# A change to a kernel

A Trainium2 kernel in Tile for eight cores. Each change is traced through the code before it is run; then its result is given, and at the end why.

## The inputs

From the reference program:

~~~python
kernel_name = 'mk_sandwich_d1_jaxref_r4_da72ca'
_drawn_inputs = setup_float32
def setup_float32(seed: int=0):
    np.random.seed(seed)
    _w = jnp.asarray
    def _L0_attn_setup():
        import jax, jax.numpy as jnp
        import numpy as np
        DIM = 256
        DIM_HEAD = 64
        HEADS = DIM // DIM_HEAD
        B, N = (2, 512)
        LN_EPS = 1e-05
        RMS_EPS = 1e-08
        def _rmsnorm(x, gamma):
            d = x.shape[-1]
            norm = jnp.linalg.norm(x, axis=-1, keepdims=True) * d ** (-0.5)
            return x / jnp.maximum(norm, RMS_EPS) * gamma
        def _layernorm(x, gamma, beta):
            mu = jnp.mean(x, axis=-1, keepdims=True)
            var = jnp.var(x, axis=-1, keepdims=True)
            return (x - mu) * jax.lax.rsqrt(var + LN_EPS) * gamma + beta
        key = jax.random.key(0)
        ks = jax.random.split(key, 8)
        s = DIM ** (-0.5)
        return {'x': jax.random.normal(ks[0], (B, N, DIM), dtype=jnp.float32), 'ln_gamma': jnp.ones((DIM,), jnp.float32), 'ln_beta': jnp.zeros((DIM,), jnp.float32), 'q_gamma': jnp.ones((DIM_HEAD,), jnp.float32), 'k_gamma': jnp.ones((DIM_HEAD,), jnp.float32), 'w_q': jax.random.normal(ks[1], (DIM, DIM), jnp.float32) * s, 'w_k': jax.random.normal(ks[2], (DIM, DIM), jnp.float32) * s, 'w_v': jax.random.normal(ks[3], (DIM, DIM), jnp.float32) * s, 'w_o': jax.random.normal(ks[4], (DIM, DIM), jnp.float32) * s, 'b_o': jnp.zeros((DIM,), jnp.float32)}
    _L0_attn_in = _L0_attn_setup()
    def _L0_ffn_setup():
        import jax, jax.numpy as jnp
        import numpy as np
        B, S, H, E = (2, 2048, 256, 8)
        SCALE = 0.5
        key = jax.random.key(0)
        k1, k2 = jax.random.split(key)
        x = jax.random.normal(k1, (B, S, H), dtype=jnp.float32)
        gate_w = jax.random.normal(k2, (E, H), dtype=jnp.float32) * 0.02
        coeff = SCALE * (1.0 + 0.05 * jnp.arange(E, dtype=jnp.float32))
        expert_w = coeff[:, None, None] * jnp.eye(H, dtype=jnp.float32)
        return {'x': x, 'gate_w': gate_w, 'expert_w': expert_w}
    _L0_ffn_in = _L0_ffn_setup()
    _d = {'L0_attn_x': _L0_attn_in['x'], 'L0_attn_ln_gamma': _L0_attn_in['ln_gamma'], 'L0_attn_ln_beta': _L0_attn_in['ln_beta'], 'L0_attn_q_gamma': _L0_attn_in['q_gamma'], 'L0_attn_k_gamma': _L0_attn_in['k_gamma'], 'L0_attn_w_q': _L0_attn_in['w_q'], 'L0_attn_w_k': _L0_attn_in['w_k'], 'L0_attn_w_v': _L0_attn_in['w_v'], 'L0_attn_w_o': _L0_attn_in['w_o'], 'L0_attn_b_o': _L0_attn_in['b_o'], 'L0_ffn_gate_w': _L0_ffn_in['gate_w'], 'L0_ffn_expert_w': _L0_ffn_in['expert_w']}
    _x0 = _d['L0_attn_x']
    _d['L0_attn_x'] = jax.random.normal(jax.random.fold_in(jax.random.key(0), 1), (2, 2048, 256), dtype=_x0.dtype)
    del _x0
    return _d
def setup_float32(seed=0):
    import zlib
    import numpy as np
    out = dict(_drawn_inputs(seed))
    spreads = {'L0_attn_ln_gamma': (1.0, 0.2),
     'L0_attn_ln_beta': (0.0, 0.1),
     'L0_attn_q_gamma': (1.0, 0.2),
     'L0_attn_k_gamma': (1.0, 0.2),
     'L0_attn_b_o': (0.0, 0.1)}
    factors = {}
    for name, (base, spread) in spreads.items():
        noise = np.random.default_rng([zlib.crc32(name.encode()), seed]).standard_normal(out[name].shape)
        drawn = base * np.exp(spread * noise) if base else spread * noise
        out[name] = jnp.asarray(drawn.astype(out[name].dtype))
    for name, factor in factors.items():
        out[name] = (out[name] * factor).astype(out[name].dtype)
    return out
def setup_inputs():
    return {k: jnp.asarray(v).astype(jnp.bfloat16) for k, v in setup_float32(0).items()}
~~~

## The kernel

This version passes the check below.

~~~python
import numpy as np
from concourse import mybir
import concourse.bass as bass
from concourse.libnrt import (
    PhysicalAddress,
    get_dma_mask_from_physical,
    logical_to_physical_core_id,
)
F32 = mybir.dt.float32
BF = mybir.dt.bfloat16
U32 = mybir.dt.uint32
AF = mybir.ActivationFunctionType
ALU = mybir.AluOpType
POOL = mybir.EngineType.Pool
SP = mybir.EngineType.SP
P = 128
EPS = 1e-5
NT = 4
NH = 4
DH = 64
VW = NH * (DH + 1)
NE = 8
def input_shard_spec():
    return {"L0_attn_x": ("core_a", ("core_b", "hbm"), None)}
def _engines(ps, pd, taken, want):
    free = get_dma_mask_from_physical(ps, pd) & ~taken
    mine = [e for e in range(16) if free >> e & 1][:want]
    assert len(mine) == want
    return sum(1 << e for e in mine)
def _constants():
    import ml_dtypes
    gsel = np.zeros((8, 4, P))
    for j in range(4):
        for hh in range(2):
            gsel[2 * j + hh, j, hh * 64:(hh + 1) * 64] = 1.0
    b = ml_dtypes.bfloat16
    return np.eye(P).astype(b), gsel.reshape(8, -1).astype(b)
def kernel(tc, ins, outs):
    nc = tc.nc
    x = ins["L0_attn_x"]
    out = outs[0]
    from contextlib import ExitStack
    with ExitStack() as es:
        sb = es.enter_context(tc.tile_pool(name="sb", bufs=1))
        wk = es.enter_context(tc.tile_pool(name="wk", bufs=2))
        ps = es.enter_context(tc.tile_pool(name="ps", bufs=1, space=bass.MemoryType.PSUM))
        KW = 2 * 256
        VC = 2 * VW
        def kvtile(name):
            return sb.tile([P, KW + VC], BF, name=name)
        def kview(t):
            return t[:, 0:KW].rearrange("p (m k) -> p m k", m=2)
        def vview(t):
            return t[:, KW:KW + VC].rearrange("p (t h d) -> p t h d", t=2, h=NH)
        own = [kvtile(f"own{c}") for c in range(2)]
        remote = [[kvtile(f"rem{c}{i}") for i in range(3)] for c in range(2)]
        G = [sb.tile([P, 8, 256], BF, name=f"G{i}") for i in range(NT)]
        x_sb = sb.tile([P, NT, 256], BF, name="x_sb")
        wqkv = sb.tile([P, 3, 2, 256], BF, name="wqkv")
        ident_t = sb.tile([P, P], BF, name="ident")
        ident = ident_t[:]
        gsel = sb.tile([P, 4, P], BF, name="gsel")
        sel = sb.tile([P, 4, P], BF, name="sel")
        e0_t = sb.tile([P, P], BF, name="e0")
        e0 = e0_t[:]
        iota = sb.tile([P, NE, P], BF, name="iota")
        gb = sb.tile([4, P], BF, name="gb")
        gbf = sb.tile([P, 4], F32, name="gbf")
        qkg = sb.tile([8, 2, DH], BF, name="qkg")
        wo = sb.tile([P, 2, 256], BF, name="wo")
        gw = sb.tile([P, 256], BF, name="gw")
        bo = sb.tile([P, 256], BF, name="bo")
        ew = sb.tile([P, NE, 2, 256], BF, name="ew")
        eps2 = sb.tile([P, 1], F32, name="eps2")
        eps1 = sb.tile([P, 1], F32, name="eps1")
        rn = sb.tile([P, 512], BF, name="rn")
        mhalf = sb.tile([P, 4], F32, name="mhalf")
        cen = sb.tile([P, 2, 256], BF, name="cen")
        xc = sb.tile([P, NT, 256], F32, name="xc")
        xv = x[0].rearrange("(t p) f -> p t f", p=P)
        id_np, gs_np = _constants()
        id_d = nc.inline_tensor(id_np, name="ident_tab")
        gs_d = nc.inline_tensor(gs_np, name="gsel_tab")
        def wview(n):
            return ins[n].rearrange("(o p) i -> p o i", p=P)
        nc.vector.memset(rn[:], 0.0)
        nc.scalar.preload_act_table_set("natural_log_exp_and_others")
        nc.vector.memset(gsel[:], 0.0)
        nc.vector.memset(eps2[:], EPS * EPS)
        nc.vector.memset(eps1[:], EPS)
        nc.vector.memset(gw[:], 0.0)
        nc.vector.memset(bo[:], 0.0)
        nc.sync.dma_start(out=x_sb[:, 0:2, :], in_=xv[:, 0:2, :])
        nc.scalar.dma_start(out=ident, in_=id_d[:, :])
        nc.sync.dma_start(out=wqkv[:, 0], in_=wview("L0_attn_w_q"))
        nc.scalar.dma_start(out=wqkv[:, 1], in_=wview("L0_attn_w_k"))
        nc.sync.dma_start(out=x_sb[:, 2:4, :], in_=xv[:, 2:4, :])
        nc.scalar.dma_start(out=gb[0:2, :], in_=ins["L0_attn_ln_gamma"].rearrange("(i p) -> i p", p=P))
        nc.scalar.dma_start(out=gb[2:4, :], in_=ins["L0_attn_ln_beta"].rearrange("(i p) -> i p", p=P))
        nc.sync.dma_start(out=wqkv[:, 2], in_=wview("L0_attn_w_v"))
        nc.sync.dma_start(out=gsel[0:8].rearrange("p j c -> p (j c)"), in_=gs_d[:, :])
        nc.sync.dma_start(out=qkg[:, 0, :], in_=ins["L0_attn_q_gamma"].rearrange("(o d) -> o d", o=1).to_broadcast([8, DH]))
        nc.sync.dma_start(out=qkg[:, 1, :], in_=ins["L0_attn_k_gamma"].rearrange("(o d) -> o d", o=1).to_broadcast([8, DH]))
        nc.sync.dma_start(out=wo[:], in_=wview("L0_attn_w_o"))
        nc.sync.dma_start(out=gw[0:8, :], in_=ins["L0_ffn_gate_w"][:, :])
        nc.sync.dma_start(out=bo[0:1, :], in_=ins["L0_attn_b_o"].rearrange("(o d) -> o d", o=1))
        ewv = ins["L0_ffn_expert_w"].rearrange("e (o p) h -> p e o h", p=P)
        nc.sync.dma_start(out=ew[:, 0:4], in_=ewv[:, 0:4])
        nc.sync.dma_start(out=ew[:, 4:8], in_=ewv[:, 4:8])
        cc = es.enter_context(tc.collective(
            replica_groups=[list(range(8))],
            shared_outs=[t[:] for t in remote[0] + remote[1] + G],
            sems=8 + 2 * NT))
        sem_kv, sem_kvs = [cc.sems[0:2], cc.sems[2:4]], [cc.sems[4:6], cc.sems[6:8]]
        sem_g, sem_gs = cc.sems[8:8 + NT], cc.sems[8 + NT:]
        es.enter_context(tc.manual_schedule(engines={
            mybir.EngineType.PE, mybir.EngineType.Activation, mybir.EngineType.DVE, POOL}))
        nc.gpsimd.memset(mhalf[:], -0.5)
        for e in range(NE):
            nc.gpsimd.memset(iota[:, e, :], float(e))
        nc.vector.memset(sel[:], 0.0)
        self_ = sel[:].rearrange("p j c -> p (j c)")
        for hh in range(2):
            nc.vector.memset(self_[hh * 64:(hh + 1) * 64, hh:512:130], 1.0)
        nc.vector.memset(e0, 0.0)
        nc.vector.memset(e0_t[0:1, :], 1.0)
        for t in own:
            nc.vector.memset(vview(t)[:, :, :, DH:DH + 1], 1.0)
        wu = ps.tile([P, 512], F32, name="wu", tag="m", bufs=3)
        def warm(n, tag):
            w_ = ps.tile([P, 512], F32, name="wu", tag=tag, bufs=3 if tag == "m" else 1)
            for _ in range(n):
                nc.tensor.matmul(w_[:], lhsT=ident, rhs=sel[:].rearrange("p j c -> p (j c)"), start=True, stop=True)
        for _ in range(9):
            nc.tensor.matmul(wu[:], lhsT=rn[:, 0:128], rhs=rn[:], start=True, stop=True)
        def mtile(dt=F32):
            n = 512 if dt == F32 else 1024
            return ps.tile([P, n], dt, name="m", tag="m", bufs=3)
        z = sb.tile([P, NT, 256], BF, name="z")
        xnT = sb.tile([P, 2, 512], BF, name="xnT")
        qT = sb.tile([P, 2, 512], BF, name="qT")
        wqkT = sb.tile([P, 2, 512], BF, name="wqkT")
        wvT = sb.tile([P, 2, 256], BF, name="wvT")
        mv = sb.tile([P, NT, 2], F32, name="mv")
        lv = sb.tile([P, NT], F32, name="lv")
        rs = sb.tile([P, NT], F32, name="rs")
        nc.vector.memset(cen[:], -1.0 / 256)
        def stats01(c):
            for t in (2 * c, 2 * c + 1):
                st = wk.tile([P, 6], F32, name="st")
                nc.vector.bn_stats(st[:], x_sb[:, t, :])
                nc.vector.bn_aggr(mv[:, t, :], st[:])
        def rstd0(c):
            s = slice(2 * c, 2 * c + 2)
            nc.scalar.activation(lv[:, s], mv[:, s, 1], AF.Ln, scale=1.0 + EPS, bias=eps2[:])
            nc.scalar.activation(rs[:, s], lv[:, s], AF.Exp, scale=-0.5)
        def zmul(c):
            for t in (2 * c, 2 * c + 1):
                nc.vector.tensor_scalar(z[:, t, :], x_sb[:, t, :], mv[:, t, 0:1], rs[:, t:t + 1],
                                        op0=ALU.subtract, op1=ALU.mult)
        def ztrans(c):
            tp = [mtile(BF) for _ in range(2)]
            for i in range(2):
                for d in range(2):
                    nc.tensor.transpose(tp[i][:, d * 128:(d + 1) * 128],
                                        z[:, 2 * c + d, i * 128:(i + 1) * 128], ident)
            return tp
        def chunk(c):
            return slice(c * 256, (c + 1) * 256)
        def proj1(c, w):
            o = ps.tile([P, 2, 256], F32, name="proj", tag="m" if w else "O", bufs=3 if w else 1)
            for j in range(2):
                for i in range(2):
                    nc.tensor.matmul(o[:, j, :], lhsT=wqkT[:, i, (2 * w + j) * 128:(2 * w + j + 1) * 128],
                                     rhs=xnT[:, i, chunk(c)], start=(i == 0), stop=(i == 1))
            return o
        def vproj(c):
            vv = mtile()
            for d in range(2):
                for i in range(2):
                    nc.tensor.matmul(vv[:, d * 256:(d + 1) * 256],
                                     lhsT=xnT[:, i, (2 * c + d) * 128:(2 * c + d + 1) * 128], rhs=wvT[:, i, :],
                                     start=(i == 0), stop=(i == 1))
            return vv
        def vevac(c, vv, eng):
            o = vview(own[c])[:, :, :, 0:DH]
            i_ = vv[:].rearrange("p (t h d) -> p t h d", t=2, h=NH)
            if eng == "act":
                nc.scalar.copy(o, i_)
            else:
                nc.vector.tensor_copy(o, i_)
        def selmm(sq):
            ss = mtile()
            for n, j in enumerate((2, 3, 0, 1)):
                nc.tensor.matmul(ss[:, 0:256], lhsT=sel[:, j, :], rhs=sq[:, j, :], start=(n == 0), stop=(n == 3))
            return ss
        def clamp(ss):
            sc = wk.tile([8, 256], F32, name="sc")
            nc.vector.tensor_scalar(sc[:], ss[0:8, 0:256], 64.0 * 1e-16, None, op0=ALU.max)
            return sc
        def rnorm(c, sc):
            ls = wk.tile([8, 256], F32, name="ls")
            nc.scalar.activation(ls[:], sc[:], AF.Ln)
            nc.scalar.activation(rn[0:8, chunk(c)], ls[:], AF.Exp, scale=-0.5)
        def gselmm(c):
            rep = ps.tile([P, 4, 256], F32, name="rep", tag="S", bufs=2)
            for j in (2, 3, 0, 1):
                nc.tensor.matmul(rep[:, j, :], lhsT=gsel[:, j, :], rhs=rn[:, chunk(c)], start=True, stop=True)
            return rep
        sqs, qks = {}, {}
        for c_ in range(2):
            sqs[c_] = wk.tile([P, 4, 256], BF, name="sq")
            qks[c_] = wk.tile([P, 4, 256], BF, name="qks")
        def square(c, w, o):
            nc.scalar.activation(sqs[c][:, 2 * w:2 * w + 2, :], o[:], AF.Square)
        def evac(c, w, o):
            nc.vector.tensor_copy(qks[c][:, 2 * w:2 * w + 2, :], o[:])
        def mults(c, qk, rep):
            nc.vector.tensor_tensor(kview(own[c]), qk[:, 2:4, :], rep[:, 2:4, :], op=ALU.mult)
            nc.vector.tensor_tensor(qT[:, :, chunk(c)], qk[:, 0:2, :], rep[:, 0:2, :], op=ALU.mult)
        def xnevac(c, tp):
            nc.scalar.activation(xnT[:, 0, chunk(c)], tp[0][:, 0:256], AF.Identity, scale=gbf[:, 0:1], bias=gbf[:, 2:3])
            nc.vector.tensor_scalar(xnT[:, 1, chunk(c)], tp[1][:, 0:256], gbf[:, 1:2], gbf[:, 3:4],
                                    op0=ALU.mult, op1=ALU.add)
        def wtrans(ws):
            pt = ps.tile([P, 2, 2, 128], BF, name="pt", tag="S" if ws < 2 else "O", bufs=2 if ws < 2 else 1)
            for i in range(2):
                for o in range(2):
                    nc.tensor.transpose(pt[:, i, o, :], wqkv[:, ws, o, i * 128:(i + 1) * 128], ident)
            return pt
        wT4 = wqkT[:].rearrange("p i (w c) -> p i w c", w=2)
        def fold(pt):
            return pt[:].rearrange("p i o k -> p i (o k)")
        for o in range(2):
            blk = cen[:, o, o * 128:(o + 1) * 128]
            nc.vector.tensor_tensor(blk, blk, ident, op=ALU.add)
        ptk, ptq = wtrans(1), wtrans(0)
        gbp = mtile(BF)
        nc.tensor.transpose(gbp[:, 0:4], gb[:], ident_t[0:4, 0:4])
        ptv = wtrans(2)
        stats01(0)
        rstd0(0)
        nc.scalar.copy(wT4[:, :, 1, :], fold(ptk))
        nc.vector.tensor_copy(gbf[:], gbp[:, 0:4])
        zmul(0)
        tp0 = ztrans(0)
        xnevac(0, tp0)
        warm(4, "m")
        nc.vector.tensor_copy(wT4[:, :, 0, :], fold(ptq))
        stats01(1)
        nc.scalar.copy(wvT[:], fold(ptv))
        k0 = proj1(0, 1)
        square(0, 1, k0)
        q0 = proj1(0, 0)
        square(0, 0, q0)
        gq8 = sb.tile([8, DH], F32, name="gq8")
        nc.gpsimd.tensor_tensor(gq8[:], qkg[:, 0, :], qkg[:, 1, :], op=ALU.mult)
        nc.gpsimd.tensor_scalar(gq8[:], gq8[:], 8.0, None, op0=ALU.mult)
        gsq = gsel[0:8, 0:2, :].rearrange("p j (h d) -> p (j h) d", h=2)
        nc.gpsimd.tensor_tensor(gsq, gsq, gq8[:].unsqueeze(1).to_broadcast([8, 4, DH]), op=ALU.mult)
        rstd0(1)
        evac(0, 1, k0)
        warm(2, "m")
        ss0 = selmm(sqs[0])
        evac(0, 0, q0)
        sc0 = clamp(ss0)
        vv0 = vproj(0)
        rnorm(0, sc0)
        zmul(1)
        tp1 = ztrans(1)
        xnevac(1, tp1)
        rep0 = gselmm(0)
        vevac(0, vv0, "act")
        mults(0, qks[0], rep0)
        k1 = proj1(1, 1)
        q1 = proj1(1, 0)
        square(1, 1, k1)
        square(1, 0, q1)
        evac(1, 1, k1)
        evac(1, 0, q1)
        def exchange(c):
            src, dst = own[c], remote[c]
            for arm in tc.SwitchCoreId([POOL], n=256):
                lg = arm.logical
                base4 = lg - lg % 4
                me = lg % 4
                ps_ = int(arm) % 128
                def transfer(d, taken, want, sem):
                    pd = logical_to_physical_core_id(base4 + (me ^ d), arm.node_id_4, trn_type="TRN2")
                    pa = PhysicalAddress.from_phys(pd)
                    return bass.RemoteDMATransfer(
                        dma_engine_mask=_engines(ps_, pd, taken, want), srcs=[src[:]],
                        dsts=[bass.Dst(dst[d - 1][:], rid=pa.rid, pnc=pa.pnc, write_sem=sem.sem)])
                cc.remote_dma_fused([transfer(1, 0, 16, sem_kv[c][0])], local_sem=sem_kvs[c][0])
                cc.remote_dma_fused([transfer(2, 0xff00, 8, sem_kv[c][1]), transfer(3, 0x00ff, 8, sem_kv[c][1])],
                                    local_sem=sem_kvs[c][1])
            cc.wait_inc(sem_kv[c][0], 16, acquire=[dst[0][:]])
            cc.wait_inc(sem_kv[c][1], 16, acquire=[d[:] for d in dst[1:]])
        loc = own
        rem = remote[0] + remote[1]
        own0, own1, (par0, *far0), (par1, *far1) = own[0], own[1], remote[0], remote[1]
        runs = [(0, [own0, par0]), (1, [own0, par0]), (0, [own1, par1] + far0), (1, [own1, par1]),
                (0, far1), (1, far0 + far1),
                (2, [own0, own1, par0, par1] + far0 + far1), (3, [own0, own1, par0, par1] + far0 + far1)]
        steps, seen = [], {}
        for t, chunks in runs:
            left = sum(len(c) for u, c in runs if u == t) - seen.get(t, 0) - len(chunks)
            for n, kv in enumerate(chunks):
                end = None
                if n == len(chunks) - 1:
                    end = "final" if left == 0 else "add" if t in seen else "park"
                steps.append((t, kv, n == 0, end, t in seen))
            seen[t] = seen.get(t, 0) + len(chunks)
        oloc = [sb.tile([P, NH, DH + 1], F32, name=f"oloc{t}") for t in range(NT)]
        NS = len(steps)
        Sb, PPb, Ob = {}, {}, [None]
        def qk_mm(n):
            t, pair = steps[n][0:2]
            S = ps.tile([P, 2, 2, 2, 128], F32, name="S", tag="S", bufs=2)
            kt = kview(pair)
            for j in range(2):
                for m in range(2):
                    for r in range(2):
                        rows = slice(r * 64, (r + 1) * 64)
                        nc.tensor.matmul(S[:, r, j, m, :], lhsT=kt[rows, m, j * 128:(j + 1) * 128],
                                         rhs=qT[rows, m, t * 128:(t + 1) * 128], start=True, stop=True)
            Sb[n] = S
        def expo(n):
            pp = wk.tile([P, 2, 2, 2, 128], BF, name="pp", bufs=4)
            nc.scalar.activation(pp[:], Sb.pop(n)[:], AF.Exp)
            PPb[n] = pp
        def pv_mm(n):
            t, pair, first, end, parked = steps[n]
            pp = PPb.pop(n)
            if first:
                Ob[0] = ps.tile([P, 512], F32, name="O", tag="O")
            O = Ob[0]
            vt = vview(pair)
            for j in range(2):
                for h in range(NH):
                    nc.tensor.matmul(O[:, h * 65:(h + 1) * 65], lhsT=pp[:, h % 2, j, h // 2, :],
                                     rhs=vt[:, j, h, :], start=(first and j == 0 and h == 0),
                                     stop=(end is not None and j == 1 and h == 3), skip_group_check=True)
            Ov = O[:, 0:VW].rearrange("p (h d) -> p h d", h=NH)
            if end == "park":
                nc.vector.tensor_copy(oloc[t][:], Ov)
            elif end == "add":
                nc.vector.tensor_tensor(oloc[t][:], oloc[t][:], Ov, op=ALU.add)
            elif end == "final":
                g = ffn(t, O, oloc[t] if parked else None)
                bg.append([next(g) + 1, g, t])
        woT = sb.tile([P, 2, 256], BF, name="woT")
        ewT = sb.tile([P, NE, 2, 256], BF, name="ewT")
        gwT = sb.tile([P, 2, 8], BF, name="gwT")
        def prep():
            st = wk.tile([1, 6], F32, name="bst")
            nc.vector.bn_stats(st[:], bo[0:1, :])
            bmv = wk.tile([1, 2], F32, name="bmv")
            nc.vector.bn_aggr(bmv[:], st[:])
            nc.vector.tensor_scalar(bo[0:1, :], bo[0:1, :], bmv[:, 0:1], None, op0=ALU.subtract)
            tp = mtile(BF)
            for i in range(2):
                nc.tensor.transpose(tp[:, i * 128:(i + 1) * 128], gw[:, i * 128:(i + 1) * 128], ident)
            nc.vector.tensor_copy(gwT[:], tp[:, 0:256].rearrange("p (i k) -> p i k", i=2)[:, :, 0:8])
            yield 1
            tp = mtile()
            for i in range(2):
                for o in range(2):
                    nc.tensor.matmul(tp[:, i * 256:(i + 1) * 256], lhsT=wo[:, o, i * 128:(i + 1) * 128], rhs=cen[:, o, :],
                                     start=(o == 0), stop=(o == 1))
            nc.vector.tensor_copy(woT[:], tp[:].rearrange("p (i k) -> p i k", i=2))
            yield 1
            for e in range(0, NE, 2):
                tp = mtile(BF)
                for d in range(2):
                    for i in range(2):
                        for o in range(2):
                            c = (d * 4 + i * 2 + o) * 128
                            nc.tensor.transpose(tp[:, c:c + 128], ew[:, e + d, o, i * 128:(i + 1) * 128], ident)
                for d in range(2):
                    nc.vector.tensor_copy(ewT[:, e + d], tp[:, d * 512:(d + 1) * 512].rearrange("p (i k) -> p i k", i=2))
                yield 1
        done = [False]
        gaps = [[2, 1, 1, 1, 1, 0, 2, 0, 1, 1, 1, 1, 1, 0, 2],
                [2, 1, 1, 1, 1, 0, 1, 0, 1, 99] + [9] * 5,
                [2, 1, 1, 1, 1, 0, 99] + [9] * 8,
                [9] * 15]
        def ffn(t, oa, ol):
            gap = iter(gaps[t])
            def cp(o, i):
                if done[0]:
                    nc.scalar.copy(o, i)
                else:
                    nc.vector.tensor_copy(o, i)
            def rstd(src, eps, name):
                r = wk.tile([P, 1], F32, name=name + "r")
                if done[0]:
                    junk = wk.tile([P, 256], BF, name="junk")
                    ss_ = wk.tile([P, 1], F32, name=name + "q")
                    nc.scalar.activation(junk[:], src, AF.Square, accum_out=ss_[:])
                    l = wk.tile([P, 1], F32, name=name + "l")
                    nc.scalar.activation(l[:], ss_[:], AF.Ln, scale=1.0 / 256, bias=eps1[:] if eps is None else eps)
                    nc.scalar.activation(r[:], l[:], AF.Exp, scale=-0.5)
                    return r
                st = wk.tile([P, 6], F32, name=name + "s")
                nc.vector.bn_stats(st[:], src)
                mv_ = wk.tile([P, 2], F32, name=name + "m")
                nc.vector.bn_aggr(mv_[:], st[:])
                v = wk.tile([P, 1], F32, name=name + "v")
                nc.vector.tensor_scalar(v[:], mv_[:, 1:2], EPS if eps is None else eps, None, op0=ALU.add)
                nc.gpsimd.tensor_tensor(r[:], v[:], mhalf[:, 0:1], op=ALU.pow)
                return r
            t2 = wk.tile([P, NH, DH + 1], F32, name="t2")
            oav = oa[:, 0:VW].rearrange("p (h d) -> p h d", h=NH)
            if ol is None:
                nc.vector.tensor_copy(t2[:], oav)
            else:
                nc.vector.tensor_tensor(t2[:], oav, ol[:], op=ALU.add)
            rec = wk.tile([P, NH, 1], F32, name="rec")
            nc.vector.reciprocal(rec[:], t2[:, :, DH:DH + 1])
            on = wk.tile([P, NH, DH], BF, name="on")
            nc.vector.tensor_tensor(on[:], t2[:, :, 0:DH], rec[:].to_broadcast([P, NH, DH]), op=ALU.mult)
            yield next(gap)
            tp = mtile(BF)
            onf = on[:].rearrange("p h d -> p (h d)")
            for i in range(2):
                nc.tensor.transpose(tp[:, i * 128:(i + 1) * 128], onf[:, i * 128:(i + 1) * 128], ident)
            oT = wk.tile([P, 2, 128], BF, name="oT")
            cp(oT[:], tp[:, 0:256].rearrange("p (i k) -> p i k", i=2))
            yield next(gap)
            y = mtile()
            nc.tensor.matmul(y[:, 0:256], lhsT=e0, rhs=bo[:], start=True, stop=False)
            for i in range(2):
                nc.tensor.matmul(y[:, 0:256], lhsT=oT[:, i, :], rhs=woT[:, i, :], start=False, stop=(i == 1))
            r1 = rstd(y[:, 0:256], None, "ya")
            yield next(gap)
            x2 = wk.tile([P, 256], BF, name="x2", bufs=4)
            nc.vector.scalar_tensor_tensor(x2[:], y[:, 0:256], r1[:], xc[:, t, :], op0=ALU.mult, op1=ALU.add)
            yield next(gap)
            tp = mtile(BF)
            for i in range(2):
                nc.tensor.transpose(tp[:, i * 128:(i + 1) * 128], x2[:, i * 128:(i + 1) * 128], ident)
            x2T = wk.tile([P, 2, 128], BF, name="x2T", bufs=3)
            cp(x2T[:], tp[:, 0:256].rearrange("p (i k) -> p i k", i=2))
            yield next(gap)
            sc = mtile()
            for i in range(2):
                nc.tensor.matmul(sc[:, 0:8], lhsT=x2T[:, i, :], rhs=gwT[:, i, :], start=(i == 0), stop=(i == 1))
            m8 = wk.tile([P, 8], F32, name="m8")
            nc.vector.max(m8[:], sc[:, 0:8])
            i8 = wk.tile([P, 8], U32, name="i8")
            nc.vector.max_index(i8[:], m8[:], sc[:, 0:8])
            ix = wk.tile([P, 1], BF, name="ix")
            nc.vector.tensor_copy(ix[:], i8[:, 0:1])
            yield next(gap)
            st = wk.tile([P, 6], F32, name="zs")
            nc.vector.bn_stats(st[:], x2[:])
            mv2 = wk.tile([P, 2], F32, name="zm")
            nc.vector.bn_aggr(mv2[:], st[:])
            we = wk.tile([P, 1], F32, name="we", bufs=4)
            nc.vector.tensor_scalar(we[:], mv2[:, 1:2], EPS, EPS, op0=ALU.add, op1=ALU.mult)
            yield next(gap)
            rp = mtile()
            nc.tensor.matmul(rp[:, 0:128], lhsT=ix[:].to_broadcast([P, P]), rhs=ident, start=True, stop=True)
            ir = wk.tile([P, 1, 128], BF, name="ir")
            cp(ir[:, 0, :], rp[:, 0:128])
            yield next(gap)
            oh = wk.tile([P, NE, 1, 128], BF, name="oh", bufs=3)
            mx = wk.tile([P, 2, NE, 128], BF, name="mx", bufs=3)
            for q in range(2):
                es_ = slice(q * 4, (q + 1) * 4)
                nc.vector.tensor_tensor(oh[:, es_, 0, :], ir[:].to_broadcast([P, 4, 128]), iota[:, es_, :], op=ALU.is_equal)
                for i in range(2):
                    eng = nc.gpsimd if i == 1 and q == 1 and not done[0] else nc.vector
                    eng.tensor_tensor(mx[:, i, es_, :], oh[:, es_, 0, :],
                                      x2T[:, i:i + 1, :].to_broadcast([P, 4, 128]), op=ALU.mult)
                yield next(gap)
            tag = (None, "O", "S", "S")[t]
            y = ps.tile([P, 512], F32, name="yt", tag=tag, bufs=2 if tag == "S" else 1) if done[0] else mtile()
            for i in range(2):
                nc.tensor.matmul(y[:, i * 128:(i + 1) * 128], lhsT=x2T[:, i, :], rhs=ident, start=(i == 0), stop=False,
                                 skip_group_check=True)
            for e in range(NE):
                for i in range(2):
                    nc.tensor.matmul(y[:, 0:256], lhsT=mx[:, i, e, :], rhs=ewT[:, e, i, :], start=False,
                                     stop=(e == NE - 1 and i == 1), skip_group_check=True)
                if e % 2 == 1 and e < NE - 1:
                    yield next(gap)
            yield next(gap)
            st = wk.tile([P, 6], F32, name="was")
            nc.vector.bn_stats(st[:], y[:, 0:256])
            mv3 = wk.tile([P, 2], F32, name="wam")
            nc.vector.bn_aggr(mv3[:], st[:])
            r3 = wk.tile([P, 1], F32, name="war")
            a = wk.tile([P, 256], F32, name="a", bufs=3)
            if done[0]:
                l = wk.tile([P, 1], F32, name="wal")
                nc.scalar.activation(l[:], mv3[:, 1:2], AF.Ln, bias=we[:])
                nc.scalar.activation(r3[:], l[:], AF.Exp, scale=-0.5)
                nc.gpsimd.tensor_scalar(a[:], x2[:], mv[:, t, 0:1], None, op0=ALU.add)
                u = wk.tile([P, 256], F32, name="u", bufs=3)
                if t == NT - 1:
                    nc.vector.tensor_scalar(u[:], y[:, 0:256], mv3[:, 0:1], None, op0=ALU.subtract)
                    yield next(gap)
                    nc.vector.scalar_tensor_tensor(G[t][:, 0, :], u[:], r3[:], a[:], op0=ALU.mult, op1=ALU.add)
                else:
                    nm = wk.tile([P, 1], F32, name="nm")
                    nc.vector.tensor_scalar(nm[:], mv3[:, 0:1], r3[:], -1.0, op0=ALU.mult, op1=ALU.mult)
                    nc.scalar.activation(u[:], y[:, 0:256], AF.Identity, scale=r3[:], bias=nm[:])
                    yield next(gap)
                    nc.vector.tensor_tensor(G[t][:, 0, :], u[:], a[:], op=ALU.add)
            else:
                v = wk.tile([P, 1], F32, name="wav")
                nc.vector.tensor_scalar(v[:], mv3[:, 1:2], we[:], None, op0=ALU.add)
                nc.gpsimd.tensor_tensor(r3[:], v[:], mhalf[:, 0:1], op=ALU.pow)
                mr = wk.tile([P, 1], F32, name="mr")
                nc.gpsimd.tensor_tensor(mr[:], mv3[:, 0:1], r3[:], op=ALU.mult)
                nc.gpsimd.tensor_tensor(mr[:], mv[:, t, 0:1], mr[:], op=ALU.subtract)
                yield next(gap)
                nc.vector.tensor_scalar(a[:], x2[:], mr[:], None, op0=ALU.add)
                nc.vector.scalar_tensor_tensor(G[t][:, 0, :], y[:, 0:256], r3[:], a[:], op0=ALU.mult, op1=ALU.add)
        def send(t):
            ov = out[:, :, :].flatten_outer_dims().rearrange("(r t p) f -> t p r f", r=8, t=NT)
            final = t == NT - 1
            if final:
                for c_ in range(2):
                    for d_ in range(2):
                        cc.wait_inc(sem_kvs[c_][d_], 16, acquire_for_writing=[own[c_][:]], block_collective=True)
            for arm in tc.SwitchCoreId([POOL, SP], n=256):
                lg = arm.logical
                me = lg % 8
                if me == 0:
                    cc.wait_inc(sem_g[t], 16 + 6 * 8, acquire=[G[t][:]])
                    nc.sync.dma_start(out=ov[t], in_=G[t][:])
                else:
                    pd = logical_to_physical_core_id(lg - me, arm.node_id_4, trn_type="TRN2")
                    ps_ = int(arm) % 128
                    pa = PhysicalAddress.from_phys(pd)
                    nq = 16 if me == 1 else 8
                    cc.remote_dma_fused([bass.RemoteDMATransfer(
                        dma_engine_mask=_engines(ps_, pd, 0, nq), srcs=[G[t][:, 0, :]],
                        dsts=[bass.Dst(G[t][:, me, :], rid=pa.rid, pnc=pa.pnc, write_sem=sem_g[t].sem)])],
                        local_sem=sem_gs[t])
                    if final:
                        for t_ in range(NT):
                            cc.wait_inc(sem_gs[t_], nq, acquire_for_writing=[G[t_][:, 0, :]], block_collective=True)
        bg = []
        def pump():
            for it in list(bg):
                it[0] -= 1
                while it[0] == 0:
                    it[0] = next(it[1], None)
                if it[0] is None:
                    bg.remove(it)
                    if it[2] is not None:
                        send(it[2])
        exchange(0)
        qk_mm(0)
        expo(0)
        ss1 = selmm(sqs[1])
        sc1 = clamp(ss1)
        vv1 = vproj(1)
        qk_mm(1)
        rnorm(1, sc1)
        expo(1)
        rep1 = gselmm(1)
        mults(1, qks[1], rep1)
        vevac(1, vv1, "dve")
        exchange(1)
        for t in range(NT):
            nc.gpsimd.tensor_scalar(xc[:, t, :], x_sb[:, t, :], mv[:, t, 0:1], None, op0=ALU.subtract)
        pv_mm(0)
        bg.append([1, prep(), None])
        for n in range(2, NS):
            if n == 2:
                qk_mm(2)
            expo(n)
            if n + 1 < NS:
                qk_mm(n + 1)
            pv_mm(n - 1)
            pump()
        done[0] = True
        pv_mm(NS - 1)
        left = {it[2]: it[1] for it in bg}
        for t in (2, 1, 2, 3, 3, 1, 2, 1, 3, 3, 1, 3, 2, 1, 3, 2, 3, 2, 3, 3, 2, 3, 1, 3, 3, 3, 2, 2, 3, 3):
            if next(left[t], None) is None:
                send(t)
~~~

## The check

Each version is built for the chip and then run in the instruction-level simulator with its race detector on. The run must end, and the outputs must be finite and agree with the reference within bounds. A version can fail by a data race, a semaphore race, a deadlock, NaN or inf, wrong values, a read of memory that it has not written, or a refusal by the build. The simulator fills memory that was never written with NaN and refuses most reads of bytes that still belong to an earlier tile. Tile gives a tile its slot at its first write; tiles of one tag take their slots in the order in which the code first writes them, while other ready work may be reordered; a deadlock over slots is found when the kernel is built.

## Change 1, to the kernel above

~~~diff
--- before.py
+++ after.py
@@ -20,6 +20,7 @@
 DH = 64
 VW = NH * (DH + 1)
 NE = 8
+SMAX = 1e-3
 def input_shard_spec():
     return {"L0_attn_x": ("core_a", ("core_b", "hbm"), None)}
 def _engines(ps, pd, taken, want):
@@ -55,6 +56,7 @@
         own = [kvtile(f"own{c}") for c in range(2)]
         remote = [[kvtile(f"rem{c}{i}") for i in range(3)] for c in range(2)]
         G = [sb.tile([P, 8, 256], BF, name=f"G{i}") for i in range(NT)]
+        G2 = sb.tile([P, 8, NT, 256], BF, name="G2")
         x_sb = sb.tile([P, NT, 256], BF, name="x_sb")
         wqkv = sb.tile([P, 3, 2, 256], BF, name="wqkv")
         ident_t = sb.tile([P, P], BF, name="ident")
@@ -109,10 +111,11 @@
         nc.sync.dma_start(out=ew[:, 4:8], in_=ewv[:, 4:8])
         cc = es.enter_context(tc.collective(
             replica_groups=[list(range(8))],
-            shared_outs=[t[:] for t in remote[0] + remote[1] + G],
-            sems=8 + 2 * NT))
+            shared_outs=[t[:] for t in remote[0] + remote[1] + G + [G2]],
+            sems=10 + 2 * NT))
         sem_kv, sem_kvs = [cc.sems[0:2], cc.sems[2:4]], [cc.sems[4:6], cc.sems[6:8]]
-        sem_g, sem_gs = cc.sems[8:8 + NT], cc.sems[8 + NT:]
+        sem_g, sem_gs = cc.sems[8:8 + NT], cc.sems[8 + NT:8 + 2 * NT]
+        sem_g2, sem_gs2 = cc.sems[8 + 2 * NT:]
         es.enter_context(tc.manual_schedule(engines={
             mybir.EngineType.PE, mybir.EngineType.Activation, mybir.EngineType.DVE, POOL}))
         nc.gpsimd.memset(mhalf[:], -0.5)
@@ -327,7 +330,7 @@
             Sb[n] = S
         def expo(n):
             pp = wk.tile([P, 2, 2, 2, 128], BF, name="pp", bufs=4)
-            nc.scalar.activation(pp[:], Sb.pop(n)[:], AF.Exp)
+            nc.scalar.activation(pp[:], Sb.pop(n)[:], AF.Exp, scale=0.0)
             PPb[n] = pp
         def pv_mm(n):
             t, pair, first, end, parked = steps[n]
@@ -361,6 +364,7 @@
             tp = mtile(BF)
             for i in range(2):
                 nc.tensor.transpose(tp[:, i * 128:(i + 1) * 128], gw[:, i * 128:(i + 1) * 128], ident)
+            bound()
             nc.vector.tensor_copy(gwT[:], tp[:, 0:256].rearrange("p (i k) -> p i k", i=2)[:, :, 0:8])
             yield 1
             tp = mtile()
@@ -380,12 +384,20 @@
                 for d in range(2):
                     nc.vector.tensor_copy(ewT[:, e + d], tp[:, d * 512:(d + 1) * 512].rearrange("p (i k) -> p i k", i=2))
                 yield 1
+        g2_ = sb.tile([8, DH], F32, name="gg2")
+        gm8 = sb.tile([8, 8], F32, name="gm8")
+        safe_t = sb.tile([8, 1], mybir.dt.int32, name="safe")
+        def bound():
+            nc.vector.tensor_tensor(g2_[:], gq8[:], gq8[:], op=ALU.mult)
+            nc.vector.max(gm8[:], g2_[:])
+            nc.vector.tensor_scalar(safe_t[:], gm8[:, 0:1], SMAX * SMAX, None, op0=ALU.is_le)
         done = [False]
         gaps = [[2, 1, 1, 1, 1, 0, 2, 0, 1, 1, 1, 1, 1, 0, 2],
                 [2, 1, 1, 1, 1, 0, 1, 0, 1, 99] + [9] * 5,
                 [2, 1, 1, 1, 1, 0, 99] + [9] * 8,
                 [9] * 15]
-        def ffn(t, oa, ol):
+        def ffn(t, oa, ol, dst=None):
+            dst = G[t][:, 0, :] if dst is None else dst
             gap = iter(gaps[t])
             def cp(o, i):
                 if done[0]:
@@ -476,7 +488,7 @@
                                       x2T[:, i:i + 1, :].to_broadcast([P, 4, 128]), op=ALU.mult)
                 yield next(gap)
             tag = (None, "O", "S", "S")[t]
-            y = ps.tile([P, 512], F32, name="yt", tag=tag, bufs=2 if tag == "S" else 1) if done[0] else mtile()
+            y = ps.tile([P, 512], F32, name="yt", tag=tag, bufs=2 if tag == "S" else 1) if done[0] and tag else mtile()
             for i in range(2):
                 nc.tensor.matmul(y[:, i * 128:(i + 1) * 128], lhsT=x2T[:, i, :], rhs=ident, start=(i == 0), stop=False,
                                  skip_group_check=True)
@@ -502,13 +514,13 @@
                 if t == NT - 1:
                     nc.vector.tensor_scalar(u[:], y[:, 0:256], mv3[:, 0:1], None, op0=ALU.subtract)
                     yield next(gap)
-                    nc.vector.scalar_tensor_tensor(G[t][:, 0, :], u[:], r3[:], a[:], op0=ALU.mult, op1=ALU.add)
+                    nc.vector.scalar_tensor_tensor(dst, u[:], r3[:], a[:], op0=ALU.mult, op1=ALU.add)
                 else:
                     nm = wk.tile([P, 1], F32, name="nm")
                     nc.vector.tensor_scalar(nm[:], mv3[:, 0:1], r3[:], -1.0, op0=ALU.mult, op1=ALU.mult)
                     nc.scalar.activation(u[:], y[:, 0:256], AF.Identity, scale=r3[:], bias=nm[:])
                     yield next(gap)
-                    nc.vector.tensor_tensor(G[t][:, 0, :], u[:], a[:], op=ALU.add)
+                    nc.vector.tensor_tensor(dst, u[:], a[:], op=ALU.add)
             else:
                 v = wk.tile([P, 1], F32, name="wav")
                 nc.vector.tensor_scalar(v[:], mv3[:, 1:2], we[:], None, op0=ALU.add)
@@ -518,7 +530,7 @@
                 nc.gpsimd.tensor_tensor(mr[:], mv[:, t, 0:1], mr[:], op=ALU.subtract)
                 yield next(gap)
                 nc.vector.tensor_scalar(a[:], x2[:], mr[:], None, op0=ALU.add)
-                nc.vector.scalar_tensor_tensor(G[t][:, 0, :], y[:, 0:256], r3[:], a[:], op0=ALU.mult, op1=ALU.add)
+                nc.vector.scalar_tensor_tensor(dst, y[:, 0:256], r3[:], a[:], op0=ALU.mult, op1=ALU.add)
         def send(t):
             ov = out[:, :, :].flatten_outer_dims().rearrange("(r t p) f -> t p r f", r=8, t=NT)
             final = t == NT - 1
@@ -581,7 +593,63 @@
             pump()
         done[0] = True
         pv_mm(NS - 1)
+        safe = nc.values_load(safe_t[0:1, 0:1], min_val=0, max_val=1)
         left = {it[2]: it[1] for it in bg}
         for t in (2, 1, 2, 3, 3, 1, 2, 1, 3, 3, 1, 3, 2, 1, 3, 2, 3, 2, 3, 3, 2, 3, 1, 3, 3, 3, 2, 2, 3, 3):
             if next(left[t], None) is None:
                 send(t)
+        def exact(t):
+            kvs = own + rem
+            O = ps.tile([P, 512], F32, name="O", tag="O")
+            def scores(n, rows, m):
+                S = mtile()
+                for d in range(2):
+                    nc.tensor.matmul(S[:, d * 256:(d + 1) * 256], lhsT=qT[rows, m, t * 128:(t + 1) * 128],
+                                     rhs=kview(kvs[n + d])[rows, m, :], start=True, stop=True)
+                return S
+            for h in range(NH):
+                rows, m = slice(h % 2 * 64, h % 2 * 64 + 64), h // 2
+                xm = wk.tile([P, 4], F32, name="xm")
+                for n in range(0, 8, 2):
+                    S = scores(n, rows, m)
+                    nc.vector.tensor_reduce(xm[:, n // 2:n // 2 + 1], S[:], axis=mybir.AxisListType.X, op=ALU.max)
+                nb = wk.tile([P, 1], F32, name="nb")
+                nc.vector.tensor_reduce(nb[:], xm[:], axis=mybir.AxisListType.X, op=ALU.max)
+                nc.vector.tensor_scalar(nb[:], nb[:], -1.0, None, op0=ALU.mult)
+                for n in range(0, 8, 2):
+                    S = scores(n, rows, m)
+                    pr = wk.tile([P, 512], BF, name="pr")
+                    nc.scalar.activation(pr[:], S[:], AF.Exp, bias=nb[:])
+                    tp = mtile(BF)
+                    for j in range(4):
+                        nc.tensor.transpose(tp[:, j * 128:(j + 1) * 128], pr[:, j * 128:(j + 1) * 128], ident)
+                    pT = wk.tile([P, 4, 128], BF, name="pT")
+                    nc.vector.tensor_copy(pT[:], tp[:, 0:512].rearrange("p (j q) -> p j q", j=4))
+                    for j in range(4):
+                        nc.tensor.matmul(O[:, h * 65:(h + 1) * 65], lhsT=pT[:, j, :],
+                                         rhs=vview(kvs[n + j // 2])[:, j % 2, h, :],
+                                         start=(h == 0 and n == 0 and j == 0), stop=(h == NH - 1 and n == 6 and j == 3),
+                                         skip_group_check=True)
+            for _ in ffn(t, O, None, G2[:, 0, t, :]):
+                pass
+        with tc.If(safe < 1):
+            for t in range(NT):
+                exact(t)
+            ov = out[:, :, :].flatten_outer_dims().rearrange("(r t p) f -> t p r f", r=8, t=NT)
+            for arm in tc.SwitchCoreId([POOL, SP], n=256):
+                lg = arm.logical
+                me = lg % 8
+                if me == 0:
+                    cc.wait_inc(sem_g2, 16 + 6 * 8, acquire=[G2[:]])
+                    for t in range(NT):
+                        nc.sync.dma_start(out=ov[t], in_=G2[:, :, t, :])
+                else:
+                    pd = logical_to_physical_core_id(lg - me, arm.node_id_4, trn_type="TRN2")
+                    ps_ = int(arm) % 128
+                    pa = PhysicalAddress.from_phys(pd)
+                    nq = 16 if me == 1 else 8
+                    cc.remote_dma_fused([bass.RemoteDMATransfer(
+                        dma_engine_mask=_engines(ps_, pd, 0, nq), srcs=[G2[:, 0]],
+                        dsts=[bass.Dst(G2[:, me], rid=pa.rid, pnc=pa.pnc, write_sem=sem_g2.sem)])],
+                        local_sem=sem_gs2)
+                    cc.wait_inc(sem_gs2, nq, acquire_for_writing=[G2[:, 0]], block_collective=True)
~~~

### Trace

1. The hunks in order.
 - `SMAX = 1e-3`: a new constant.
 - `G2`: an SBUF tile [P, 8, 4, 256] bf16, 16 KiB per partition.
 - `cc`: `G2` joins `shared_outs`; `sems` goes from 16 to 18. `sem_gs` gets an upper bound, and `sem_g2, sem_gs2` take the rest.
 - `expo`: `scale=0.0`.
 - `prep`: calls `bound()`, which uses the new tiles `g2_`, `gm8` and `safe_t`.
 - `ffn`: a `dst` argument replaces `G[t][:, 0, :]` at three writes; `yt` uses tag "m" when `tag` is None.
 - Tail: `values_load`, `exact(t)`, and a `tc.If(safe < 1)` that recomputes, gathers over `sem_g2` and writes `out` again.

2. Semaphore slices. `cc.sems[8:12]` is `sem_g`, `[12:16]` is `sem_gs`, and `cc.sems[16:]` of 18 has two entries, so the unpacking matches. No index is shared with the older semaphores.

3. Does `scale=0.0` spoil the result? ScalarE computes func(scale*in+bias), per the Trainium skill's ScalarE page, so every `pp` element is exp(0)=1. The sums are 2048 and the output is the mean of V: finite, but not the softmax of the reference. The first result written to `out` is therefore wrong unless scores are tiny. The answer depends on the branch.

4. Value of `safe`. `gq8` is q_gamma*k_gamma*8, with gammas drawn as exp(0.2*noise), so its entries are near 8 and the squared maximum is well over 64. `is_le` against 1e-6 gives 0, stored as int32 0. `safe < 1` holds on all eight cores, since the gammas are the same everywhere, and the exact branch is taken.

5. Are the operands of `bound()` written first? `gq8` is written by Pool from `qkg` and scaled by 8 before `exchange(0)`. `prep` first runs in `pump()` at n=2, after `g2_`, `gm8`, `safe_t` and `bound` are defined. `nc.vector.max` takes 64 values and gives 8. All operands are SBUF tiles on partitions 0 to 7, and `values_load` reads partition 0, which was written. The generator's first part finishes long before `pv_mm(NS - 1)`. This closes.

6. `scores` in `exact`. For h=0: rows 0:64, m=0; for h=3: rows 64:128, m=1. That matches `qk_mm`, whose r is h%2 and m is h//2. lhsT is [64,128], rhs is [64,256], and the output is [128 queries, 512 keys] in one bank. Two single-matmul groups with `start=True` share the bank: the second clears bits, not data, and nothing accumulates in either. `kvs` has 2 own and 6 remote tiles, 8*256=2048 keys; n runs 0,2,4,6 and n+d reaches 7. The six remote ones were all acquired in `exchange`.

7. Maximum and exponent. `xm` gets four columns, n//2 = 0..3, all written before `nb` reduces them. `nb` becomes the negated maximum, and the ScalarE activation with `bias=nb[:]` keeps values at or below 1. The denominator is at least about 1, so no inf or NaN arises. Since `qT` already holds the factor 8 and gammas, no scale is missing.

8. The P·V product. `pr` is bf16 and the transposes land in `mtile(BF)`, columns 0:512, unit step and even runs. Block j holds keys of tile n+j//2, half j%2, which are exactly the indices in `vview(kvs[n + j // 2])[:, j % 2, h, :]`. `start` is true only at h=0,n=0,j=0. Does head 1 at columns 65:130 then add to stale data? The Trainium skill's PSUM page says first_mm clears the bits of the whole 2 KiB bank, so the first write of later columns overwrites, and the next 15 add. Columns stop at 260 of 512. This matches the softmax numerator and sum.

9. PSUM slots. "m" has 3 banks, "S" 2*2 banks and "O" one: 8. In `exact`, S is consumed by a reduce or by ACT before more than three are needed; `tp` is consumed by a copy. In `ffn` at t=1, `yt` takes tag "O" while the attention O was in it: the last reader of O is the copy to `t2` at the start, so the single slot is free before `yt` is first written. At t=0 the tag is None, and the new `done[0] and tag` sends it to `mtile()`, avoiding an untagged allocation. At t=2,3 the tag is "S", whose earlier tiles are finished. Next trip's O waits on the t=1 `yt`, whose readers are already issued. No cycle appears.

10. The generator. Yields in the tail form: 8 up to `ir`, 2 in the q loop, 3 in the e loop, one after it and one near the end, 15 in all. Each `gaps[t]` has 15 entries, so `next(gap)` never exhausts. `for _ in ffn(...)` drains it.

11. Other data for the second pass. `xc`, `mv`, `woT`, `ewT`, `gwT`, `bo`, `iota` and `e0` persist in bufs=1 tiles. `bo` is centred once, in `prep`. The last `acquire_for_writing=[own...]` in `send(3)` permits writes, but `exact` only reads `own`. `dst` is G2[:, 0, t, :], four trips filling all of G2[:, 0].

12. Gather. Core me=1 uses 16 engines and six others 8 each: 16+48=64, and core 0 waits for 16+6*8=64. Senders wait for their own nq on `sem_gs2`. Seven senders write disjoint G2[:, me], and core 0's own slot comes from its DVE, covered by `acquire=[G2[:]]`. Source G2[:, 0] and destination G2[:, me] are both 4*256 elements. No early count can satisfy the wait, as 64 is the full total.

13. Two writes of `out`. Core 0 first writes `ov[t]` from `G[t]` and later from `G2[:, :, t, :]`. Could the earlier DMA land last? The Trainium skill's DMA page says the queue does not order them. Both DMAs name the same DRAM tensor, and Tile tracks write-after-write through tile and tensor accesses and generates the waits. The second view has the same t p r f shape. The block is also scheduled as a unit. This closes on Tile's tracking.

14. Space. The main tiles come to roughly 130 KiB per partition with `G2` and the small new wk tiles, well below the 208 KiB limit.

15. What remains is structural: `tc.If` inside `manual_schedule`, holding a `SwitchCoreId` and remote DMAs. No printed line forbids it, and every core takes the same branch, so no waiter lacks its sender. The riskiest access is the second write of `out`, closed by the tracked dependency of step 13. The forecast is that the exact branch replaces the uniform-attention result and the check is passed, with a residual risk from the builder's treatment of the nested branch.

Verdict before the run: it passes the check (chance of passing: 67 in 100).

### Result

The version deadlocked.

~~~text
concourse.bass_interp.DeadlockException: Deadlock detected!
Tile G2_115 (needed by I-160, InstRemoteDMABroadcastHostgenTriggerAnt from kernel.py::112) is waiting for a slot of tag 'G2' (without tag= or offset=, a tile's tag is its name) of pool 'sb' (bufs=1); all of that tag's slots are held by G2_113.
If the tiles on a line above must be live at the same time, raise bufs= for their tag or give some of them another tag.
Core 0, ins I-335, BassTileSwitchBlock from kernel.py::286 deadlocked waiting for instruction I-160, InstRemoteDMABroadcastHostgenTriggerAnt from kernel.py::112 to start in instruction I-335
Core 0, ins I-848, InstRemoteWaitInc from kernel.py::300 deadlocked waiting for instruction I-160, InstRemoteDMABroadcastHostgenTriggerAnt from kernel.py::112 to complete in instruction I-848
Core 0, ins I-848, InstRemoteWaitInc from kernel.py::300 deadlocked waiting for instruction I-595, InstRemoteDMAHostgenTriggerAnt from kernel.py::298 to start in instruction I-848
Core 0, ins I-848, InstRemoteWaitInc from kernel.py::300 deadlocked waiting for instruction I-721, InstRemoteDMAHostgenTriggerAnt from kernel.py::298 to start in instruction I-848
Core 0, ins I-848, InstRemoteWaitInc from kernel.py::300 deadlocked waiting for instruction I-369, InstRemoteDMAHostgenTriggerAnt from kernels/tile_own_562b9625
~~~

## Trying a fix

The message says that G2_115 needs the one slot of tag 'G2' in pool 'sb' and that G2_113 holds it. A tile without `tag=` or `offset=` takes its name as tag. The line for G names its four tiles f"G{i}", so G[2] is already called "G2"; the change adds a second tile with name="G2". The numbers 113 and 115 fit that order, with G[3] between them. Both tiles are in shared_outs, so both must be live for the collective, and I-160, a remote instruction of line 112, cannot start; the exchange and its waits stand behind it. The last line of the message is cut. Step 14 counted bytes, not tags. The new tile needs a name of its own. More bufs for 'G2' would enlarge G[2]'s slot to the larger size. The other new names, gg2, gm8, safe, xm, nb, pr and pT, meet no older tile of their pools.

~~~diff
--- before.py
+++ after.py
@@ -57,5 +57,5 @@
         remote = [[kvtile(f"rem{c}{i}") for i in range(3)] for c in range(2)]
         G = [sb.tile([P, 8, 256], BF, name=f"G{i}") for i in range(NT)]
-        G2 = sb.tile([P, 8, NT, 256], BF, name="G2")
+        G2 = sb.tile([P, 8, NT, 256], BF, name="Gexact")
         x_sb = sb.tile([P, NT, 256], BF, name="x_sb")
         wqkv = sb.tile([P, 3, 2, 256], BF, name="wqkv")
~~~

With its own tag the new tile gets its own 16 KiB per partition beside the four G tiles, within the space that step 14 counted, and I-160 can start. The patch adds no instruction. The remaining risk lies in what the deadlock hid: the values_load, the tc.If around SwitchCoreId and the remote DMAs, and the second write of out. Steps 6, 8, 10 and 12 hold on a recount, so passing is likelier than not. Chance of passing: 72 in 100.

The patched version passed the check.

The run confirms that the new name cures the fault. The exact branch must also have run, since the uniform attention of step 3 would miss the reference. The patch adds no ordering and gives up no part of the change; against the kernel before the change, the new tile costs one 16 KiB slot per partition. That the other new names clash with nothing was read from the code. The patched version was not run on a chip.

## Why change 1 failed

The message gives the rule: without `tag=` or `offset=`, a tile's name is its tag. Tiles of one tag share `bufs` slots, and `sb` is opened with `bufs=1`. Two tiles in `shared_outs` cannot take turns in one slot, because both must be live for the collective. Before the change each of the four f-string names had one tile.

On a chip. The build stops while the instructions are being ordered, so no program exists and nothing reaches a chip.

The trace in hindsight. Step 1 recorded the new tile by shape and size, without its `name=` argument, and no later step compared names in `sb`. Step 9 examined slots only for the PSUM tags "m", "S" and "O". The total of step 14 assumes a slot for the tile alone. Its figure of roughly 130 KiB is also low: the tiles of `sb` and `wk` come to a little over 150 KiB, still below the limit it names.

Step 12 likewise checked that the senders' `G2[:, me]` are disjoint from one another, without asking whether `G2` has a slot apart from `G[2]`. Expanding `f"G{i}"`, one line above the new declaration, would have shown the collision before the run.

Step 15 named the second write of `out` as the riskiest access and left its doubt on `tc.If`. The patched version keeps both unchanged and passes. The counts in steps 2, 10 and 12 hold when recounted.

To carry over. When a change adds a named tile to a pool, compare its name with every name and tag in that pool, with f-string names expanded, because a tile without `tag=` or `offset=` takes its name as tag. Tiles of one tag that must be live at the same time, as two tiles listed in `shared_outs` must, need a slot each.
